# A change to a kernel

A Trainium2 kernel in raw Bass. Each change is traced through the code before it is run; then its result is given, and at the end why.

## The inputs

From the reference program:

~~~python
kernel_name = 'mk_xattn_ffn_d1_seqx_r8_72e220'
~~~

The reference program's inputs, by name, type and shape:

~~~text
x: float32 [64, 64, 128]
ctx_1024: float32 [64, 64, 128]
mask_BxS2_ff1: float32 [64, 64]
L0_xattn_wq: float32 [128, 128]
L0_xattn_wk: float32 [128, 128]
L0_xattn_wv: float32 [128, 128]
L0_xattn_ln_gamma: float32 [128]
L0_xattn_ln_beta: float32 [128]
L0_xattn_dense_w: float32 [128, 128]
L0_xattn_dense_b: float32 [128]
L0_ffn_ln1_g: float32 [128]
L0_ffn_ln1_b: float32 [128]
L0_ffn_ln2_g: float32 [128]
L0_ffn_ln2_b: float32 [128]
L0_ffn_Wq: float32 [128, 128]
L0_ffn_bq: float32 [128]
L0_ffn_Wk: float32 [128, 128]
L0_ffn_bk: float32 [128]
L0_ffn_Wv: float32 [128, 128]
L0_ffn_bv: float32 [128]
L0_ffn_Wp: float32 [128, 128]
L0_ffn_bp: float32 [128]
L0_ffn_gate_W: float32 [128, 8]
L0_ffn_gate_b: float32 [8]
L0_ffn_exp_W1: float32 [8, 128, 512]
L0_ffn_exp_b1: float32 [8, 512]
L0_ffn_exp_W2: float32 [8, 512, 128]
L0_ffn_exp_b2: float32 [8, 128]
~~~

## The kernel

This version passes the check below. Parts that the changes do not touch are left out, as marked.

~~~python
from contextlib import ExitStack
import concourse.bass as bass
from concourse import mybir
ALU = mybir.AluOpType
ACT = mybir.ActivationFunctionType
AX = mybir.AxisListType
F32 = mybir.dt.float32
F32R = mybir.dt.float32r
BF16 = mybir.dt.bfloat16
U32 = mybir.dt.uint32
I32 = mybir.dt.int32
P = 128
LANES = (0, 1)
EPS_X = 1e-5
EPS_K = 1e-6
EPS_A = 1e-6
MASKED = -1e30
def xattn_attention_moe(nc: bass.Bass, a, out):
    B, S, D = a["x"].shape
    HEADS = 16
    HD = D // HEADS
    TILES = B * S // P
    T = 4
    N = T * P
    GROUPS = TILES // T
    E, _, H = a["L0_ffn_exp_W1"].shape
    CH = H // P
    BPT = P // S
    HG = HEADS // 2
    UNITS = 2 * T
    SCALE = float(HD) ** -0.5
    TOKENS = B * S
    ROW = D + 2
    BLOCKS = (2 * TOKENS + E * (P - 1)) // P
    SPARE = E * TOKENS
    RING = 8
    PAIRS = 2 * TOKENS
# ... lines 38 to 44 left out
    with ExitStack() as ctx:
        def sb(name, shape, dt=F32):
            return ctx.enter_context(nc.sbuf_tensor(name, shape, dt))
        def lanes(name, shape, dt=F32):
            return [sb(f"{name}{u}", shape, dt) for u in LANES]
        def sems(names):
            return [ctx.enter_context(nc.semaphore(n)) for n in names.split()]
        bank = [ctx.enter_context(nc.psum_tensor(f"bank{k}", [P, 512], F32)) for k in range(8)]
        score_bank, probT_bank, pv_bank, front_bank, end_bank = bank[0:2], bank[2], bank[3], bank[4:7], bank[7]
        ident = sb("ident", [P, P])
# ... lines 55 to 66 left out
        before = sb("before", [P, P], BF16)
        ones_bf = sb("ones_bf", [P, P], BF16)
        row0 = sb("row0", [P, T, 2])
        blank = sb("blank", [P, ROW])
# ... lines 71 to 194 left out
        def col(v):
            return v.rearrange("(p o) -> p o", o=1)
        def row(v):
            return v.rearrange("(o n) -> o n", o=1)
        def t4(ap):
            return ap.rearrange("p (t d) -> p t d", t=T)
        def over_d(ap):
            return ap.unsqueeze(2).broadcast_to([P, ap.shape[1], D])
        def over_t(ap):
            return ap.unsqueeze(1).broadcast_to([ap.shape[0], T, ap.shape[1]])
        def half(b):
            return slice(b * S, b * S + S)
# ... lines 207 to 223 left out
        def schedule(eng, opening, front, slot, finish):
            def beat(k, u):
                fixed = isinstance(k, int)
                nxt = None if fixed and k + 1 >= GROUPS else (k + 1, 1 - u)
                later = None if fixed and k + 2 >= GROUPS else (k + 2, u)
                prev = None if fixed and k < 1 else (k - 1, 1 - u)
                routed = None if fixed and k < 2 else (k - 2, u)
                for n in range(UNITS):
                    slot(n, (k, u), nxt, later, prev, routed)
            opening(0, 0)
            front(0, 0)
            opening(1, 1)
            beat(0, 0)
            beat(1, 1)
            with eng.Fori(0, GROUPS // 2 - 2) as r:
                beat(2 * r + 2, 0)
                beat(2 * r + 3, 1)
            for k in range(GROUPS - 2, GROUPS):
                beat(k, k % 2)
            finish(GROUPS - 1, 1)
        sorted_dram = nc.dram_tensor("sorted_rows", (SPARE + GROUPS * P, ROW), F32, kind="Internal").ap()
        sorted_v = sorted_dram.rearrange("(m p) c -> p m c", p=P)
        result_dram = nc.dram_tensor("result_rows", (PAIRS, D), F32, kind="Internal").ap()
        result_v = result_dram.rearrange("(j g p t) d -> g j p t d", j=2, g=GROUPS, t=T)
        send_w = [send[u][:, :, :, D + 1] for u in LANES]
        send_i = [send[u][:, :, :, D].bitcast(U32) for u in LANES]
        with nc.Block() as block:
            @block.sync
            def _(sp):
                for dst, src in weights:
                    sp.dma_start(dst, src).then_inc(w_loaded, 16)
                def load(u, group):
                    sp.dma_start(c_sb[u][:, :, :], ctx_v[group]).then_inc(c_loaded[u], 16)
                    sp.dma_start(x_sb[u][:, :, :], x_v[group]).then_inc(x_loaded[u], 16)
                    sp.dma_start(em[u][:, :], em_v[group], allow_slow_non_contiguous=True).then_inc(m_loaded[u], 16)
                for u in LANES:
                    load(u, u)
                for e in range(E):
                    sp.dma_start(w2[:, e, :, :], w2_v[e]).then_inc(moe_loaded, 16)
                    sp.dma_start(b1[:, e, :], b1_v[:, e, :], allow_slow_non_contiguous=True).then_inc(moe_loaded, 16)
                sp.dma_start(b2[:, :, :].rearrange("p e d -> p (e d)"),
                             a["L0_ffn_exp_b2"].rearrange("e d -> (e d)").rearrange("(o n) -> o n", o=1)
                             .broadcast_to([P, E * D])).then_inc(moe_loaded, 16)
                with sp.Fori(0, GROUPS // 2 - 1) as r:
                    for u in LANES:
                        k = 2 * r + u
                        sp.wait_ge(cT_ps, k + 1)
                        sp.wait_ge(em2_ok, k + 1)
                        sp.wait_ge(emb_ok, k + 1)
                        sp.wait_ge(xpb_ok, k + 1)
                        sp.wait_ge(xn_ok, k + 1)
                        load(u, k + 2)
                for u in LANES:
                    sp.wait_ge(scattered[u], GROUPS // 2 * 2 * T * 16)
                sp.wait_ge(table_ok, 1)
                def load_block(i, s):
                    turn, turn4 = (i - s) // RING, (i - s % 4) // 4
                    expert = sp.value_load(expert_of[0:1, bass.ds(i, 1)], min_val=0, max_val=E - 1)
                    place_of = sp.value_load(row_of[0:1, bass.ds(i, 1)], min_val=0, max_val=SPARE + (GROUPS - 1) * P)
                    if not (isinstance(i, int) and i < RING):
                        sp.wait_ge(returned[s], turn * 16)
                    sp.dma_start(rows[s][:, :], sorted_dram[bass.ds(place_of, P), :]).then_inc(row_loaded[s], 16)
                    if not (isinstance(i, int) and i < 4):
                        sp.wait_ge(mid_ps, 2 * i - 6)
                    sp.dma_start(w1[s % 4][:, :], a["L0_ffn_exp_W1"][bass.ds(expert, 1)].rearrange("o p h -> (o p) h"))\
                      .then_inc(w1_loaded[s % 4], 16)
                for i in range(RING):
                    load_block(i, i)
                with sp.Fori(1, BLOCKS // RING) as r:
                    for s in range(RING):
                        load_block(r * RING + s, s)
                for i in range(BLOCKS // RING * RING, BLOCKS):
                    load_block(i, i % RING)
                for s in range(RING):
                    sp.wait_ge(returned[s], ((BLOCKS - 1 - s) // RING + 1) * 16)
                for g in range(GROUPS):
                    for j in range(2):
                        sp.dma_start(first[2 * g + j], result_v[g][j]).then_inc(y_loaded[g], 16)
                for g in range(GROUPS):
                    sp.wait_ge(out_ok, g + 1)
                    sp.dma_start(out_v[g], acc[:, g, :, :]).then_inc(stored, 16)
                sp.wait_ge(stored, 16 * GROUPS)
            @block.tensor
            def _(pe):
                F0, F1, F2 = front_bank
                def per_tile(psum, lhsT, rhs):
                    for t in range(T):
                        last = pe.matmul(t4(psum[:, :])[:, t, :], lhsT[:, t * P:t * P + P], rhs, start=True, stop=True)
                    return last
                def transposes(psum, src):
                    for t in range(T):
                        last = pe.transpose(t4(psum[:, :])[:, t, :], src[:, t, :], ident[:, :])
                    return last
                def context_T(k, u):
                    pe.wait_ge(c_loaded[u], (k // 2 + 1) * 16)
                    if isinstance(k, int) and k == 1:
                        pe.wait_ge(xT_ok, 1)
                    elif not (isinstance(k, int) and k < 3):
                        pe.wait_ge(lg_ok, k - 2)
                    transposes(end_bank, c_sb[u]).then_inc(cT_ps, 1)
                def x_T(k):
                    pe.wait_ge(xn_ok, k + 1)
                    pe.wait_ge(cT_ok, k + 1)
                    transposes(end_bank, xn).then_inc(xT_ps, 1)
                def project_k(k):
                    pe.wait_ge(cT_ok, k + 1)
                    if not (isinstance(k, int) and k == 0):
                        pe.wait_ge(kf_ok, k)
                    per_tile(F1, cT, wx[:, 1, :]).then_inc(k_ps, 1)
                def project_q(k):
                    pe.wait_ge(xT_ok, k + 1)
                    if not (isinstance(k, int) and k == 0):
                        pe.wait_ge(qbd_ok, 2 * k)
                    per_tile(F2, xnT, wx[:, 0, :]).then_inc(q_ps, 1)
                def project_v(k):
                    if not (isinstance(k, int) and k == 0):
                        pe.wait_ge(vbd_ok, k)
                    per_tile(F0, cT, wx[:, 2, :]).then_inc(v_ps, 1)
                def q_T(k):
                    pe.wait_ge(qn_ok, k + 1)
                    transposes(F2, qn).then_inc(qT_ps, 1)
                def key_sums(k):
                    pe.wait_ge(kp_ok, k + 1)
                    pe.wait_ge(emb_ok, k + 1)
                    pe.wait_ge(vn_ok, k + 1)
                    for t in range(T):
                        last = pe.matmul(F0[:, t * BPT:t * BPT + BPT], kp[:, t, :], emb[:, t, :], start=True, stop=True)
                    last.then_inc(ks_ps, 1)
                def key_values(k):
                    pe.wait_ge(vp_ok, k + 1)
                    pe.wait_ge(qr_ok, k + 1)
                    for b in range(BPT):
                        for t in range(T):
                            last = pe.matmul(t4(front_bank[1 + b][:, :])[:, t, :], kp[half(b), t, :],
                                             vp[half(b), t, :], start=True, stop=True)
                    last.then_inc(kv_ps, 1)
# ... lines 360 to 370 left out
                def attention_T(k):
                    pe.wait_ge(att_ok, k + 1)
                    for part in range(2):
                        for n4 in range(4):
                            last = pe.transpose((F2, F0)[part][:, n4 * P:n4 * P + P],
                                                att[:, part, n4 * P:n4 * P + P], ident[:, :])
                    last.then_inc(aT_ps, 1)
                def dense(k):
                    pe.wait_ge(aT_ok, k + 1)
                    pe.matmul(t4(F1[:, :]), ones_r[:, :], over_t(db_hi[:, :]), start=True, stop=True)
                    pe.matmul(t4(F1[:, :]), ones_r[:, :], over_t(db_lo[:, :]), start=False, stop=True,
                              skip_group_check=True)
                    for t in range(T):
                        last = pe.matmul(t4(F1[:, :])[:, t, :], xnT[:, t * P:t * P + P], wx[:, 3, :],
                                         start=False, stop=True, skip_group_check=True)
                    last.then_inc(o_ps, 1)
                def h_T(k):
                    pe.wait_ge(h_ok, k + 1)
                    transposes(F0, hn).then_inc(hT_ps, 1)
                def project_self(k):
                    pe.wait_ge(hT_ok, k + 1)
                    h = h1T[:, :, :].rearrange("p t n -> p (t n)")
                    pe.matmul(F1[:, :], wf[:, 1, :], h, start=True, stop=True).then_inc(kf_ps, 1)
                    pe.matmul(F2[:, :], wf[:, 0, :], h, start=True, stop=True).then_inc(qf_ps, 1)
                    per_tile(F0, h, wf[:, 2, :]).then_inc(vf_ps, 1)
                def scores(k, u, n):
                    if n == 0:
                        pe.wait_ge(qbd_ok, 2 * k + 1)
                        pe.wait_ge(km0_ok, k + 1)
                    else:
                        if n == 1:
                            pe.wait_ge(qbd_ok, 2 * k + 2)
                        pe.wait_ge(km_ok, k * (UNITS - 1) + n)
                    bank_n = score_bank[n % 2]
                    pe.matmul(bank_n[:, :], ident_bf[:, :], causal[:, :].unsqueeze(1).broadcast_to([P, HG, S]),
                              start=True, stop=False)
                    pe.matmul(bank_n[:, :], qbd[u][:, n % 2, n // 2, :], km[n % 2][:, :, :],
                              start=False, stop=True).then_inc(s_ps, 1)
                def subtract_max(k, n):
                    pe.wait_ge(mx_ok, k * UNITS + (n + 1))
                    pe.matmul(score_bank[n % 2][:, :], neg_ident[:, :],
                              mx[:, n % 2, :].unsqueeze(2).broadcast_to([P, HG, S]),
                              start=False, stop=True, skip_group_check=True).then_inc(sm_ps, 1)
                def probs_T(k, n):
                    pe.wait_ge(p_ok, k * UNITS + (n + 1))
                    for j in range(4):
                        last = pe.transpose(probT_bank[:, j * P:j * P + P], pr[:, n % 2, j * P:j * P + P], ident[:, :])
                    last.then_inc(pT_ps, 1)
                def probs_values(k, u, n):
                    t = n // 2
                    pe.wait_ge(pT_ok, k * UNITS + (n + 1))
                    if n == 0:
                        pe.wait_ge(vbd_ok, k + 1)
                    if n % 2 == 0 and not (isinstance(k, int) and k * T + t == 0):
                        pe.wait_ge(y_ok, k * T + t)
                    W = 2 * BPT * (HD + 1)
                    for j in range(4):
                        hp = (n % 2) * 4 + j
                        last = pe.matmul(pv_bank[:, hp * W:hp * W + W].rearrange("p (b c) -> p b c", b=BPT),
                                         pT[:, j, :], vbd[u][:, t, :, hp, :], start=True, stop=True)
                    last.then_inc(pv_ps, 1)
                def y_T(k, u):
                    pe.wait_ge(y_ok, (k + 1) * T)
                    opened = k + 3
                    pe.wait_ge(xT_ok, min(opened, GROUPS) if isinstance(k, int) else opened)
                    if not (isinstance(k, int) and k == 0):
                        pe.wait_ge(lg_ok, k)
                    transposes(end_bank, y[u]).then_inc(yT_ps, 1)
                def project_out(k):
                    pe.wait_ge(yT_ok, k + 1)
                    per_tile(end_bank, yT, wf[:, 3, :]).then_inc(f_ps, 1)
                def a_T(k, u):
                    pe.wait_ge(a_ok, k + 1)
                    transposes(end_bank, send[u][:, :, 0, 0:D]).then_inc(aT2_ps, 1)
                def gate_logits(k):
                    pe.wait_ge(h2T_ok, k + 1)
                    lg = end_bank[:, 0:T * E].rearrange("p (t e) -> p t e", t=T)
                    pe.matmul(lg, ones_row[:, :], over_t(gb_row[:, :]), start=True, stop=True)
                    for t in range(T):
                        last = pe.matmul(lg[:, t, :], hgT[:, t, :], gate_w[:, :], start=False, stop=True,
                                         skip_group_check=True)
                    last.then_inc(lg_ps, 1)
                def ranks(k):
                    pe.wait_ge(picked_ok, k + 1)
                    pe.wait_ge(seen_ok, k + 1)
                    if not (isinstance(k, int) and k == 0):
                        pe.wait_ge(rank_ok, k)
                    rk = pv_bank[:, 288:288 + T * E].rearrange("p (t e) -> p t e", t=T)
                    pe.matmul(rk, before[:, :], picked[:, :, :], start=True, stop=True)
                    for n in range(1, T):
# ... lines 461 to 464 left out
                def opening(k, u):
                    context_T(k, u)
                    x_T(k)
                def front(k, u):
                    project_k(k)
                    project_q(k)
                    project_v(k)
                    q_T(k)
                    key_sums(k)
                    key_values(k)
                    linear_attention(k, 0)
                    linear_attention(k, 1)
                    attention_T(k)
                    dense(k)
                    h_T(k)
                    project_self(k)
                def slot(n, unit, nxt, later, prev, routed):
                    k, u = unit
                    if n == 0:
                        scores(k, u, 0)
                    subtract_max(k, n)
                    if n + 1 < UNITS:
                        if not (isinstance(k, int) and k * UNITS + n == 0):
                            pe.wait_ge(p_ok, k * UNITS + n)
                        scores(k, u, n + 1)
                    if routed and n == 2:
                        ranks(routed[0])
                    if n >= 1:
                        probs_values(k, u, n - 1)
                    if prev:
                        if n == 0:
                            y_T(*prev)
                        if n == 1:
                            project_out(prev[0])
                        if n == 6:
                            gate_logits(prev[0])
                    if nxt:
                        if n == 0:
                            project_k(nxt[0])
                            project_q(nxt[0])
                        if n == 3:
                            q_T(nxt[0])
                        if n == 4:
                            linear_attention(nxt[0], 0)
                        if n == 5:
                            attention_T(nxt[0])
                    if later and n == 7:
                        context_T(*later)
                    probs_T(k, n)
                    if nxt:
                        if n == 0:
                            project_v(nxt[0])
                        if n == 3:
                            key_sums(nxt[0])
                            key_values(nxt[0])
                        if n == 4:
                            linear_attention(nxt[0], 1)
                        if n == 5:
                            dense(nxt[0])
                    if prev and n == 5:
                        a_T(*prev)
                    if n == UNITS - 1:
                        probs_values(k, u, n)
                    if later and n == 7:
                        x_T(later[0])
                    if nxt and n == 7:
                        h_T(nxt[0])
                        project_self(nxt[0])
                def finish(k, u):
                    y_T(k, u)
                    project_out(k)
                    ranks(k - 1)
                    a_T(k, u)
                    gate_logits(k)
                    ranks(k)
                    pe.wait_ge(seen_ok, k + 2)
                    pe.matmul(pv_bank[0:1, 320:320 + E], ones_bf[:, 0:1], seen_bf[:, :], start=True, stop=True)\
                      .then_inc(count_ps, 1)
                pe.wait_ge(consts, 1)
                pe.wait_ge(w_ready, 1)
                schedule(pe, opening, front, slot, finish)
                turned, hidden, result = bank[0:2], (bank[2], bank[4], bank[5], bank[6]), (bank[3], bank[7])
                def rows_T(i, s):
                    pe.wait_ge(row_loaded[s], ((i - s) // RING + 1) * 16)
                    if not (isinstance(i, int) and i < 2):
                        pe.wait_ge(rT_ok, i - 1)
                    pe.transpose(turned[s % 2][:, 0:P], rows[s][:, 0:D], ident[:, :]).then_inc(rT_ps, 1)
                def middle(i, s):
                    pe.wait_ge(rT_ok, i + 1)
                    pe.wait_ge(w1_loaded[s % 4], ((i - s % 4) // 4 + 1) * 16)
                    if not (isinstance(i, int) and i < 2):
                        pe.wait_ge(mid_ok, CH * (i - 1))
                    for c in range(CH):
                        last = pe.matmul(hidden[2 * (s % 2) + c // 2][:, c % 2 * P:c % 2 * P + P],
                                         w1[s % 4][:, c * P:c * P + P], hT[s % 2][:, :], start=True, stop=True)
                        if c % 2:
                            last.then_inc(mid_ps, 1)
                def output(i, s):
                    expert = pe.value_load(expert_of[0:1, bass.ds(i, 1)], min_val=0, max_val=E - 1)
                    if not (isinstance(i, int) and i < 2):
                        pe.wait_ge(y2_ok, i - 1)
                    for c in range(CH):
                        pe.wait_ge(mid_ok, CH * i + c + 1)
                        last = pe.matmul(result[s % 2][:, 0:D], mid[s % 2][:, c, :],
                                         w2[:, bass.ds(expert, 1), c, :].rearrange("p o d -> p (o d)"),
                                         start=c == 0, stop=c == CH - 1)
                    last.then_inc(y2_ps, 1)
                def block_of(i, s):
                    fixed = isinstance(i, int)
                    if not (fixed and i + 1 >= BLOCKS):
                        middle(i + 1, (s + 1) % RING)
                    if not (fixed and i + 2 >= BLOCKS):
                        rows_T(i + 2, (s + 2) % RING)
                    output(i, s)
# ... lines 579 to 591 left out
            def _(act):
                A = nc.scalar.activation
                F0, F1, F2 = front_bank
                def copy_cT(k):
                    act.wait_ge(cT_ps, k + 1)
                    if not (isinstance(k, int) and k == 0):
                        act.wait_ge(v_ps, k)
                    nc.scalar.copy(cT[:, :], end_bank[:, :]).then_inc(cT_ok, 1)
                def copy_xT(k):
                    act.wait_ge(xT_ps, k + 1)
                    if not (isinstance(k, int) and k == 0):
                        act.wait_ge(o_ps, k)
                    nc.scalar.copy(xnT[:, :], end_bank[:, :]).then_inc(xT_ok, 1)
                def squares(k):
                    for w, src, ready in ((1, F1, k_ps), (0, F2, q_ps), (2, F0, v_ps)):
                        act.wait_ge(ready, k + 1)
                        last = A(sq[:, w, :], src[:, :], ACT.Square)
                    last.then_inc(sq_ok, 1)
                def q_relu(k):
                    act.wait_ge(qT_ps, k + 1)
                    A(qp[:, :], F2[:, :], ACT.Relu, bias=cols[:, BX], scale=cols[:, GX]).then_inc(qr_ok, 1)
                def copy_aT(k):
                    act.wait_ge(aT_ps, k + 1)
                    for part in range(2):
                        last = nc.scalar.copy(
                            xnT[:, part * 256:part * 256 + 256].rearrange("p (b h n) -> p n b h", b=4, n=4),
                            (F2, F0)[part][:, :].rearrange("p (n b x h) -> p n b x h", n=4, b=4, x=2)[:, :, :, 0, :])
                    last.then_inc(aT_ok, 1)
                def square_o(k):
                    act.wait_ge(o_ps, k + 1)
                    A(sq[:, 0, :], F1[:, :], ACT.Square).then_inc(o2_ok, 1)
                def copy_hT(k):
                    act.wait_ge(hT_ps, k + 1)
                    A(h1T[:, :, :], t4(F0[:, :]), ACT.Identity, bias=cols[:, B1], scale=cols[:, G1]).then_inc(hT_ok, 1)
                def keys(k, u):
                    act.wait_ge(kf_ps, k + 1)
                    for g in range(2):
                        for b in range(BPT):
                            last = A(kb[u][half(b), g, :].rearrange("p (t s) -> p t s", t=T),
                                     F1[half(g), :].rearrange("p (t b s) -> p t b s", t=T, b=BPT)[:, :, b, :],
                                     ACT.Identity, bias=cols[half(g), BK])
                        last.then_inc((kb0_ok, kf_ok)[g], 1)
                def exp_scores(k, n):
                    act.wait_ge(sm_ps, k * UNITS + (n + 1))
                    A(pr[:, n % 2, :], score_bank[n % 2][:, :], ACT.Exp).then_inc(p_ok, 1)
                def copy_pT(k, n):
                    act.wait_ge(pT_ps, k * UNITS + (n + 1))
                    if not (isinstance(k, int) and k * UNITS + n == 0):
                        act.wait_ge(pv_ps, k * UNITS + n)
                    nc.scalar.copy(pT[:, :, :], probT_bank[:, :].rearrange("p (j q) -> p j q", j=4)).then_inc(pT_ok, 1)
                def copy_yT(k):
                    act.wait_ge(yT_ps, k + 1)
                    nc.scalar.copy(yT[:, :], end_bank[:, :]).then_inc(yT_ok, 1)
                def copy_h2T(k):
                    act.wait_ge(aT2_ps, k + 1)
                    A(hgT[:, :, :], t4(end_bank[:, :]), ACT.Identity, bias=cols[:, B2], scale=cols[:, G2])\
                        .then_inc(h2T_ok, 1)
                def second_copy(k, u):
                    act.wait_ge(a_ok, k + 1)
                    nc.scalar.copy(send[u][:, :, 1, 0:D], send[u][:, :, 0, 0:D]).then_inc(copied_ok, 1)
                def exp_gap(k):
                    act.wait_ge(dl_ok, k + 1)
                    A(dlt[:, :], dlt[:, :], ACT.Exp).then_inc(e_ok, 1)
                def opening(k, u):
                    copy_cT(k)
                    copy_xT(k)
                def front(k, u):
                    squares(k)
                    q_relu(k)
                    copy_aT(k)
                    square_o(k)
                    copy_hT(k)
                    keys(k, u)
                def slot(n, unit, nxt, later, prev, routed):
                    k, u = unit
                    exp_scores(k, n)
                    if nxt and n == 3:
                        q_relu(nxt[0])
                    if nxt and n == 5:
                        copy_aT(nxt[0])
                    if later and n == 7:
                        copy_cT(later[0])
                    if prev and n == 0:
                        copy_yT(prev[0])
                    copy_pT(k, n)
                    if nxt:
                        if n == 0:
                            squares(nxt[0])
                        if n == 5:
                            square_o(nxt[0])
                    if prev:
                        if n == 5:
                            copy_h2T(prev[0])
                        if n == 6:
                            second_copy(*prev)
                        if n == 7:
                            exp_gap(prev[0])
                    if later and n == 7:
                        copy_xT(later[0])
                    if nxt and n == 7:
                        copy_hT(nxt[0])
                        keys(*nxt)
                def finish(k, u):
                    copy_yT(k)
                    copy_h2T(k)
                    second_copy(k, u)
                    exp_gap(k)
                act.wait_ge(blank_ok, 1)
                for n in range(RING):
                    step = (SPARE // P + GROUPS) // RING
                    act.dma_start(sorted_v[:, n * step:n * step + step, :],
                                  blank[:, :].unsqueeze(1).broadcast_to([P, step, ROW])).then_inc(filled, 16)
                act.wait_ge(consts, 1)
                act.wait_ge(w_ready, 1)
                schedule(act, opening, front, slot, finish)
                hidden = (bank[2], bank[4], bank[5], bank[6])
                def gelu(i, s):
                    expert = act.value_load(expert_of[0:1, bass.ds(i, 1)], min_val=0, max_val=E - 1)
                    if not (isinstance(i, int) and i < 2):
                        act.wait_ge(y2_ps, i - 1)
                    for c in range(CH):
                        if c % 2 == 0:
                            act.wait_ge(mid_ps, 2 * i + c // 2 + 1)
                        A(mid[s][:, c, :], hidden[2 * s + c // 2][:, c % 2 * P:c % 2 * P + P], ACT.Gelu,
                          bias=b1[:, bass.ds(expert, 1), c]).then_inc(mid_ok, 1)
                act.wait_ge(table_ok, 1)
                act.wait_ge(moe_loaded, (2 * E + 1) * 16)
                gelu(0, 0)
                gelu(1, 1)
                with act.Fori(1, BLOCKS // 2) as r:
                    for s in range(2):
                        gelu(2 * r + s, s)
# ... lines 724 to 726 left out
            def _(pool):
                G = nc.gpsimd
                steps = [0]
                def step(ins):
                    steps[0] += 1
                    ins.then_inc(setup, 1)
                    pool.wait_ge(setup, steps[0])
                def keep(ap, fill, compare, base, pattern, channel):
                    step(G.affine_select(out=ap, in_=ap, compare_op=compare, fill=fill, base=base,
                                         pattern=pattern, channel_multiplier=channel))
# ... lines 737 to 745 left out
                G.iota(blank[:, D:D + 1].bitcast(I32), pattern=[[0, 1]], base=PAIRS, channel_multiplier=1)\
                 .then_inc(blank_ok, 1)
                for j in range(2):
                    step(G.iota(row0[:, :, j], pattern=[[1, T]], base=j * TOKENS, channel_multiplier=T,
# ... lines 750 to 773 left out
                G.memset(xpb[:, 0, 0:1], 0.0).then_inc(consts, 1)
                def inv_sqrt(dst, src, n):
                    return G.tensor_tensor(dst, src, minus_half[:, 0:n], ALU.pow)
                def x_scale(k):
                    pool.wait_ge(x_var, k + 1)
                    inv_sqrt(x_rs[:, :], x_ve[:, :], T).then_inc(x_rstd, 1)
                def x_and_mask(k, u):
                    pool.wait_ge(m_loaded[u], (k // 2 + 1) * 16)
                    G.tensor_tensor(em2[:, :], em[u][:, :], em[u][:, :], ALU.mult).then_inc(em2_ok, 1)
                    pool.wait_ge(x_loaded[u], (k // 2 + 1) * 16)
                    if not (isinstance(k, int) and k == 0):
                        pool.wait_ge(x1_ok, k)
                    G.tensor_tensor(xpb[:, :, :], x_sb[u][:, :, :], over_t(beta_b[:, :]), ALU.add).then_inc(xpb_ok, 1)
                def qkv_scale(k):
                    pool.wait_ge(ss_ok, k + 1)
                    inv_sqrt(rs[:, :], ve[:, :], 3 * T).then_inc(qkv_rstd, 1)
                def values(k):
                    pool.wait_ge(vn_ok, k + 1)
                    pool.wait_ge(em2_ok, k + 1)
                    G.tensor_tensor(vp[:, :, :], vp[:, :, :], over_t(gamma_b[:, :]), ALU.mult).then_inc(value_step, 1)
                    pool.wait_ge(value_step, 2 * k + 1)
                    G.tensor_tensor(vp[:, :, :], vp[:, :, :], over_t(beta_b[:, :]), ALU.add).then_inc(value_step, 1)
                    pool.wait_ge(value_step, 2 * k + 2)
                    G.tensor_tensor(vp[:, :, :], vp[:, :, :], over_d(em2[:, :]), ALU.mult).then_inc(vp_ok, 1)
                def o_scale(k):
                    pool.wait_ge(oss_ok, k + 1)
                    inv_sqrt(rs[:, 0:T], ve[:, 0:T], T).then_inc(o_rstd, 1)
                def zh_scale(k):
                    pool.wait_ge(z_var, k + 1)
                    inv_sqrt(rs[:, 0:2 * T], ve[:, 0:2 * T], 2 * T).then_inc(z_rstd, 1)
                def z_bias(k, u):
                    pool.wait_ge(z_ok, k + 1)
                    G.tensor_tensor(zed[u][:, :, :], zed[u][:, :, :], over_t(bp_b[:, :]), ALU.add).then_inc(zb_ok, 1)
                def head_keys(k, u, n):
                    if n == 1:
                        pool.wait_ge(kf_ok, k + 1)
                    if not (isinstance(k, int) and k * UNITS + n < 2):
                        pool.wait_ge(s_ps, k * UNITS + (n - 1))
                    t = n // 2
                    G.tensor_tensor(km[n % 2][:, :, :],
                                    kb[u][:, n % 2, t * S:t * S + S].unsqueeze(1).broadcast_to([P, HG, S]),
                                    head8[:, :].unsqueeze(2).broadcast_to([P, HG, S]), ALU.mult).then_inc(km_ok, 1)
                def a_scale(k):
                    pool.wait_ge(a_var, k + 1)
                    inv_sqrt(e_rs[:, :], e_ve[:, :], T).then_inc(a_rstd, 1)
                def keep_residual(k, u):
                    pool.wait_ge(xa_ok, k + 1)
                    G.tensor_tensor(acc[:, k, :, :], x1[u][:, :, :], xa[:, :, :], ALU.add).then_inc(res_ok, 1)
                def scatter(k, u, j):
                    if j == 0:
                        pool.wait_ge(filled, RING * 16)
                        pool.wait_ge(slot_ok, k + 1)
                        pool.wait_ge(copied_ok, k + 1)
                    for t in range(T // 2 * (j % 2), T // 2 * (j % 2) + T // 2):
                        G.indirect_dma_start(
                            out=sorted_dram, out_offset=bass.IndirectOffsetOnAxis(ap=slot_u[u][:, j // 2, t:t + 1], axis=0),
                            in_=send[u][:, t, j // 2, :], in_offset=None).then_inc(scattered[u], 16)
                def opening(k, u):
                    x_scale(k)
                def front(k, u):
                    x_and_mask(k, u)
                    qkv_scale(k)
                    values(k)
                    o_scale(k)
                    zh_scale(k)
                    head_keys(k, u, 1)
                def slot(n, unit, nxt, later, prev, routed):
                    k, u = unit
                    for unit_n in {0: (2,), 1: (3,), 3: (6,), 4: (7,)}.get(n, ()):
                        head_keys(k, u, unit_n)
                    if prev and n == 3:
                        a_scale(prev[0])
                        keep_residual(*prev)
                    if n == 0:
                        z_bias(k, u)
                    if later and n == 5:
                        x_scale(later[0])
                    if nxt:
                        if n == 0:
                            x_and_mask(*nxt)
                        if n == 1:
                            qkv_scale(nxt[0])
                        if n == 2:
                            values(nxt[0])
                    if n == 1:
                        head_keys(k, u, 4)
                    if n == 2:
                        head_keys(k, u, 5)
                    if nxt:
                        if n == 5:
                            o_scale(nxt[0])
                        if n == 6:
                            zh_scale(nxt[0])
                        if n == 7:
                            head_keys(*nxt, 1)
                    if routed and n >= 4:
                        scatter(*routed, n - 4)
                def finish(k, u):
                    a_scale(k)
                    keep_residual(k, u)
                    for j in range(4):
                        scatter(k - 1, 1 - u, j)
                    for j in range(4):
                        scatter(k, u, j)
                schedule(pool, opening, front, slot, finish)
                def send_back(i, s):
                    pool.wait_ge(back_ok, i + 1)
                    G.indirect_dma_start(
                        out=result_dram, out_offset=bass.IndirectOffsetOnAxis(ap=rows[s][:, D:D + 1].bitcast(U32), axis=0),
                        in_=back[s % 4][:, :], in_offset=None, bounds_check=PAIRS - 1, oob_is_err=False).then_inc(returned[s], 16)
# ... lines 884 to 886 left out
            def _(dve):
                V = nc.vector
                F0, F1, F2 = front_bank
                def moments(src, st, out):
                    for t in range(T):
                        V.bn_stats(st[:, t, :], src[:, t, :])
                    dve.drain()
                    for t in range(T):
                        last = V.bn_aggr(out[:, t, :], st[:, t, :])
                    return last
                def normalize(dst, src, m, r):
                    for t in range(T):
                        last = V.tensor_scalar(dst[:, t, :], src[:, t, :], m[:, t, 0:1], r[:, t:t + 1],
                                               ALU.subtract, ALU.mult)
                    return last
                def x_moments(k, u):
                    dve.wait_ge(x_loaded[u], (k // 2 + 1) * 16)
                    moments(x_sb[u], stats, mv).then_inc(xs_b, 1)
                    dve.wait_ge(xs_b, k + 1)
                    V.tensor_scalar(x_ve[:, :], mv[:, :, 1], EPS_X, None, ALU.add).then_inc(x_var, 1)
                def x_normal(k, u):
                    dve.wait_ge(x_rstd, k + 1)
                    if not (isinstance(k, int) and k == 0):
                        dve.wait_ge(xT_ps, k)
                    normalize(xn, x_sb[u], mv, x_rs).then_inc(xn_ok, 1)
                def mask_columns(k, u):
                    dve.wait_ge(m_loaded[u], (k // 2 + 1) * 16)
                    V.tensor_tensor(emb[:, :, :], em[u][:, :].unsqueeze(2).broadcast_to([P, T, BPT]),
                                    batch2[:, :].unsqueeze(1).broadcast_to([P, T, BPT]), ALU.mult).then_inc(emb_ok, 1)
                def qkv_sums(k):
                    dve.wait_ge(sq_ok, k + 1)
                    V.tensor_reduce(ss[:, :], sq[:, :, :].rearrange("p w (t d) -> p (w t) d", t=T), AX.X,
                                    ALU.add).then_inc(sum_ok, 1)
                    dve.wait_ge(sum_ok, k + 1)
                    V.tensor_scalar(ve[:, :], ss[:, :], 1.0 / D, EPS_A, ALU.mult, ALU.add).then_inc(ss_ok, 1)
                def qkv_normal(k):
                    dve.wait_ge(qkv_rstd, k + 1)
                    for w, src, dst, ok in ((0, F2, qn, qn_ok), (2, F0, vp, vn_ok), (1, F1, kp, kn_ok)):
                        V.tensor_tensor(dst[:, :, :], t4(src[:, :]), over_d(rs[:, w * T:w * T + T]), ALU.mult)\
                            .then_inc(ok, 1)
                def keys_affine(k):
                    dve.wait_ge(kn_ok, k + 1)
                    V.tensor_tensor(kp[:, :, :], kp[:, :, :], over_t(gamma_b[:, :]), ALU.mult).then_inc(key_step, 1)
                    dve.wait_ge(key_step, 2 * k + 1)
                    V.tensor_tensor(kp[:, :, :], kp[:, :, :], over_t(beta_b[:, :]), ALU.add).then_inc(key_step, 1)
                    dve.wait_ge(key_step, 2 * k + 2)
                    V.tensor_scalar(kp[:, :, :], kp[:, :, :], 0.0, EPS_K, ALU.max, ALU.add).then_inc(kp_ok, 1)
                def q_eps(k):
                    dve.wait_ge(qr_ok, k + 1)
                    V.tensor_scalar(qp[:, :], qp[:, :], EPS_K, None, ALU.add).then_inc(qp_ok, 1)
                def key_values(k):
                    dve.wait_ge(ks_ps, k + 1)
                    V.tensor_tensor(
                        kvz[:, :, :, HD, 0:HEADS].rearrange("p t b h -> p (t b) h"),
                        F0[:, 0:T * BPT].unsqueeze(2).broadcast_to([P, T * BPT, HEADS]),
                        head16[:, :].unsqueeze(1).broadcast_to([P, T * BPT, HEADS]), ALU.mult)
                    dve.wait_ge(kv_ps, k + 1)
                    for b in range(BPT):
                        last = V.tensor_tensor(
                            kvz[:, :, b, 0:HD, 0:HEADS].rearrange("p t d h -> p t h d"),
                            front_bank[1 + b][:, :].rearrange("p (t h d) -> p t h d", t=T, h=HEADS),
                            head16[:, :].unsqueeze(1).unsqueeze(3).broadcast_to([P, T, HEADS, HD]), ALU.mult)
                    last.then_inc(kvz_ok, 1)
# ... lines 950 to 962 left out
                def o_sums(k):
                    dve.wait_ge(o2_ok, k + 1)
                    V.tensor_reduce(ss[:, 0:T], t4(sq[:, 0, :]), AX.X, ALU.add).then_inc(osum_ok, 1)
                    dve.wait_ge(osum_ok, k + 1)
                    V.tensor_scalar(ve[:, 0:T], ss[:, 0:T], 1.0 / D, EPS_A, ALU.mult, ALU.add).then_inc(oss_ok, 1)
# ... lines 968 to 983 left out
                def h_normal(k, u):
                    dve.wait_ge(z_rstd, k + 1)
                    normalize(hn, x1[u], x1_mv, rs[:, T:2 * T]).then_inc(h_ok, 1)
                def z_normal(k, u):
                    dve.wait_ge(z_rstd, k + 1)
                    normalize(zed[u], x1[u], x1_mv, rs).then_inc(z_ok, 1)
                def unit0_keys(k, u):
                    dve.wait_ge(kb0_ok, k + 1)
                    if not (isinstance(k, int) and k == 0):
                        dve.wait_ge(s_ps, k * UNITS - 1)
                    V.tensor_tensor(km[0][:, :, :], kb[u][:, 0, 0:S].unsqueeze(1).broadcast_to([P, HG, S]),
                                    head8[:, :].unsqueeze(2).broadcast_to([P, HG, S]), ALU.mult).then_inc(km0_ok, 1)
                def queries(k, u):
                    dve.wait_ge(qf_ps, k + 1)
                    for g in range(2):
                        for b in range(BPT):
                            last = V.tensor_scalar(
                                qbd[u][half(b), g, :, b * S:b * S + S],
                                F2[half(g), :].rearrange("p (t b s) -> p t b s", t=T, b=BPT)[:, :, b, :],
                                cols[half(g), BQ], SCALE, ALU.add, ALU.mult)
                        last.then_inc(qbd_ok, 1)
                def self_values(k, u):
                    dve.wait_ge(vf_ps, k + 1)
                    for odd in range(2):
                        for b in range(BPT):
                            last = V.tensor_tensor(
                                vbd[u][half(odd), :, b, :, odd * (HD + 1):odd * (HD + 1) + HD],
                                F0[half(b), :].rearrange("p (t h o d) -> p t h o d", t=T, o=2, d=HD)[:, :, :, odd, :],
                                bv_b[half(b), :].rearrange("p (h o d) -> p h o d", o=2, d=HD)[:, :, odd, :]
                                .unsqueeze(1).broadcast_to([S, T, HG, HD]), ALU.add)
                    last.then_inc(vbd_ok, 1)
                def score_max(k, n):
                    dve.wait_ge(s_ps, k * UNITS + (n + 1))
                    if not (isinstance(k, int) and k * UNITS + n < 2):
                        dve.wait_ge(sm_ps, k * UNITS + (n - 1))
                    V.tensor_reduce(mx[:, n % 2, :], score_bank[n % 2][:, :].rearrange("p (h k) -> p h k", h=HG),
                                    AX.X, ALU.max).then_inc(mx_ok, 1)
# ... lines 1021 to 1032 left out
                def project_out(k, u):
                    dve.wait_ge(f_ps, k + 1)
                    dve.wait_ge(zb_ok, k + 1)
                    if not (isinstance(k, int) and k == 0):
                        dve.wait_ge(res_ok, k)
                    V.tensor_tensor(xa[:, :, :], t4(end_bank[:, :]), zed[u][:, :, :], ALU.add).then_inc(xa_ok, 1)
                    dve.wait_ge(xa_ok, k + 1)
                    moments(xa, e_stats, e_mv).then_inc(as_b, 1)
                    dve.wait_ge(as_b, k + 1)
                    V.tensor_scalar(e_ve[:, :], e_mv[:, :, 1], EPS_X, None, ALU.add).then_inc(a_var, 1)
                def a_normal(k, u):
                    dve.wait_ge(a_rstd, k + 1)
                    if not (isinstance(k, int) and k < 2):
                        dve.wait_ge(scattered[u], (k - u) // 2 * 2 * T * 16)
                    normalize(send[u][:, :, 0, 0:D], xa, e_mv, e_rs).then_inc(a_ok, 1)
                def copy_logits(k):
                    dve.wait_ge(lg_ps, k + 1)
                    V.tensor_copy(logits[:, :, :], end_bank[:, 0:T * E].rearrange("p (t e) -> p t e", t=T))\
                        .then_inc(lg_ok, 1)
# ... lines 1052 to 1078 left out
                def slots(k, u):
                    dve.wait_ge(rank_ps, k + 1)
                    V.tensor_tensor(rank[:, :, :], pv_bank[:, 288:288 + T * E].rearrange("p (t e) -> p t e", t=T),
                                    over_t(region[:, :]), ALU.add).then_inc(rank_ok, 1)
                    V.tensor_reduce(added[:, :], picked[:, :, :].rearrange("p t e -> p e t"), AX.X, ALU.add).then_inc(slot_step, 1)
                    V.tensor_scalar(row0[:, :, :], row0[:, :, :], float(N), None, ALU.add)
                    dve.wait_ge(rank_ok, k + 1)
                    V.tensor_tensor(hot[:, :, :, :].rearrange("p j t e -> p j (t e)"),
                                    hot[:, :, :, :].rearrange("p j t e -> p j (t e)"),
# ... lines 1088 to 1096 left out
                def opening(k, u):
                    x_moments(k, u)
                    x_normal(k, u)
                def front(k, u):
# ... lines 1101 to 1111 left out
                    queries(k, u)
                def slot(n, unit, nxt, later, prev, routed):
                    k, u = unit
                    if n == 0:
                        score_max(k, 0)
                        self_values(k, u)
                    if n + 1 < UNITS:
                        score_max(k, n + 1)
                    if routed and n == 2:
                        dve.wait_ge(pv_ps, k * UNITS + n)
                        slots(*routed)
                    if n % 2 == 0 and n:
                        attended(k, u, n - 1)
                    if n == 0:
                        z_normal(k, u)
                    if prev:
                        if n == 3:
                            project_out(*prev)
                        if n == 4:
                            a_normal(*prev)
                        if n == 6:
                            copy_logits(prev[0])
                    if later:
                        if n == 5:
                            x_moments(*later)
                        if n == 7:
                            x_normal(*later)
                    if nxt:
                        if n == 0:
                            mask_columns(*nxt)
                        if n == 1:
                            qkv_sums(nxt[0])
                        if n == 2:
                            qkv_normal(nxt[0])
                            keys_affine(nxt[0])
                        if n == 3:
                            q_eps(nxt[0])
                        if n == 4:
                            divide(nxt[0])
                        if n == 6:
                            residual(*nxt)
                    if prev and n == 7:
                        top_two(prev[0])
                    if nxt and n == 7:
                        h_normal(*nxt)
                    if n == UNITS - 1:
                        attended(k, u, n)
                    if prev and n == 7:
                        gates(*prev)
                    if nxt:
                        if n == 3:
                            key_values(nxt[0])
                        if n == 5:
                            o_sums(nxt[0])
                        if n == 7:
                            unit0_keys(*nxt)
                            queries(*nxt)
                def finish(k, u):
                    project_out(k, u)
                    slots(k - 1, 1 - u)
                    a_normal(k, u)
                    copy_logits(k)
                    top_two(k)
                    gates(k, u)
                    slots(k, u)
                def then(n):
                    dve.wait_ge(table, n)
                def block_table():
                    dve.wait_ge(count_ps, 1)
                    V.tensor_tensor(full[:, :, :], pv_bank[0:1, 320:320 + E].unsqueeze(2).broadcast_to([1, E, T * GROUPS]),
                                    steps128[:, :].unsqueeze(1).broadcast_to([1, E, T * GROUPS]), ALU.is_gt).then_inc(table, 1)
                    then(1)
                    V.tensor_reduce(n_blocks[:, :], full[:, :, :], AX.X, ALU.add).then_inc(table, 1)
# ... lines 1185 to 1191 left out
                    V.tensor_tensor(past[:, :, :], block_i[:, :].unsqueeze(2).broadcast_to([1, BLOCKS, E]),
                                    last_block[:, :].unsqueeze(1).broadcast_to([1, BLOCKS, E]), ALU.is_ge).then_inc(table, 1)
                    then(6)
                    V.tensor_reduce(block_e[:, :], past[:, :, :], AX.X, ALU.add).then_inc(table, 1)
# ... lines 1196 to 1217 left out
                V.tensor_reduce(db_sum[:, :], db_raw[:, :], AX.X, ALU.add)
                V.tensor_scalar(neg_ident[:, :], ident[:, :], -1.0, None, ALU.mult).then_inc(centred, 1)
                dve.wait_ge(centred, 1)
                V.tensor_scalar(w_sum[:, :], w_sum[:, :], -1.0 / D, None, ALU.mult)
# ... lines 1222 to 1232 left out
                def turn(i, s):
                    dve.wait_ge(rT_ps, i + 1)
                    if not (isinstance(i, int) and i < 2):
                        dve.wait_ge(mid_ps, 2 * i - 2)
                    V.tensor_scalar(hT[s % 2][:, :], turned[s % 2][:, 0:P], cols[:, G2], cols[:, B2], ALU.mult, ALU.add)\
                        .then_inc(rT_ok, 1)
# ... lines 1239 to 1271 left out
_INS = ['x', 'ctx_1024', 'mask_BxS2_ff1', 'L0_xattn_wq', 'L0_xattn_wk', 'L0_xattn_wv', 'L0_xattn_ln_gamma',
# ... lines 1273 to 1276 left out
def kernel(**inputs):
# ... lines 1278 to 1283 left out
    for name in _INS:
        arr = _np.ascontiguousarray(inputs[name])
        arrays[f"in_{name}_dram"] = arr
        args[name] = nc.dram_tensor(f"in_{name}_dram", arr.shape, _mybir.dt.from_np(arr.dtype), kind="ExternalInput").ap()
    out = nc.dram_tensor("out_0_dram", (64, 64, 128), _mybir.dt.float32, kind="ExternalOutput").ap()
# ... lines 1289 to 1292 left out
~~~

## The check

Each version is built for the chip and then run in the instruction-level simulator with its race detector on. The run must end, and the outputs must be finite and agree with the reference within bounds. A version can fail by a data race, a semaphore race, a deadlock, NaN or inf, wrong values, a read of memory that it has not written, or a refusal by the build. The simulator fills memory that was never written with NaN and refuses most reads of bytes that still belong to an earlier tile.

## Change 1, to the kernel above

~~~diff
--- before.py
+++ after.py
@@ -242,7 +242,8 @@
                 beat(k, k % 2)
             finish(GROUPS - 1, 1)
         sorted_dram = nc.dram_tensor("sorted_rows", (SPARE + GROUPS * P, ROW), F32, kind="Internal").ap()
-        sorted_v = sorted_dram.rearrange("(m p) c -> p m c", p=P)
+        sorted_v = sorted_dram[0:SPARE, :].rearrange("(e g q p) c -> g p e q c", e=E, g=GROUPS, q=T)
+        spare_v = sorted_dram[SPARE:SPARE + GROUPS * P, :].rearrange("(m p) c -> p m c", p=P)
         result_dram = nc.dram_tensor("result_rows", (PAIRS, D), F32, kind="Internal").ap()
         result_v = result_dram.rearrange("(j g p t) d -> g j p t d", j=2, g=GROUPS, t=T)
         send_w = [send[u][:, :, :, D + 1] for u in LANES]
@@ -256,8 +257,15 @@
                     sp.dma_start(c_sb[u][:, :, :], ctx_v[group]).then_inc(c_loaded[u], 16)
                     sp.dma_start(x_sb[u][:, :, :], x_v[group]).then_inc(x_loaded[u], 16)
                     sp.dma_start(em[u][:, :], em_v[group], allow_slow_non_contiguous=True).then_inc(m_loaded[u], 16)
+                def fill(group):
+                    for e in range(E):
+                        sp.dma_start(sorted_v[group][:, e, :, :], blank[:, :].unsqueeze(1).broadcast_to([P, T, ROW]))\
+                          .then_inc(filled, 16)
                 for u in LANES:
                     load(u, u)
+                sp.wait_ge(blank_ok, 1)
+                for u in LANES:
+                    fill(u)
                 for e in range(E):
                     sp.dma_start(w2[:, e, :, :], w2_v[e]).then_inc(moe_loaded, 16)
                     sp.dma_start(b1[:, e, :], b1_v[:, e, :], allow_slow_non_contiguous=True).then_inc(moe_loaded, 16)
@@ -273,9 +281,12 @@
                         sp.wait_ge(xpb_ok, k + 1)
                         sp.wait_ge(xn_ok, k + 1)
                         load(u, k + 2)
+                        fill(k + 2)
+                sp.dma_start(spare_v, blank[:, :].unsqueeze(1).broadcast_to([P, GROUPS, ROW])).then_inc(filled, 16)
                 for u in LANES:
                     sp.wait_ge(scattered[u], GROUPS // 2 * 2 * T * 16)
                 sp.wait_ge(table_ok, 1)
+                sp.wait_ge(filled, (GROUPS * E + 1) * 16)
                 def load_block(i, s):
                     turn, turn4 = (i - s) // RING, (i - s % 4) // 4
                     expert = sp.value_load(expert_of[0:1, bass.ds(i, 1)], min_val=0, max_val=E - 1)
@@ -696,11 +707,6 @@
                     copy_h2T(k)
                     second_copy(k, u)
                     exp_gap(k)
-                act.wait_ge(blank_ok, 1)
-                for n in range(RING):
-                    step = (SPARE // P + GROUPS) // RING
-                    act.dma_start(sorted_v[:, n * step:n * step + step, :],
-                                  blank[:, :].unsqueeze(1).broadcast_to([P, step, ROW])).then_inc(filled, 16)
                 act.wait_ge(consts, 1)
                 act.wait_ge(w_ready, 1)
                 schedule(act, opening, front, slot, finish)
@@ -821,7 +827,8 @@
                     G.tensor_tensor(acc[:, k, :, :], x1[u][:, :, :], xa[:, :, :], ALU.add).then_inc(res_ok, 1)
                 def scatter(k, u, j):
                     if j == 0:
-                        pool.wait_ge(filled, RING * 16)
+                        pool.wait_ge(filled, E * 16)
+                        pool.wait_ge(filled, (k + 1) * E * 16)
                         pool.wait_ge(slot_ok, k + 1)
                         pool.wait_ge(copied_ok, k + 1)
                     for t in range(T // 2 * (j % 2), T // 2 * (j % 2) + T // 2):
~~~

### Trace

1. The hunks, in order.
 - DRAM views: `sorted_v` becomes a view of rows 0..SPARE as `g p e q c`; the new `spare_v` covers rows SPARE onward.
 - SP opening: new `fill(group)`, E DMAs each adding 16 to `filled`; a wait on `blank_ok`; then `fill(0)` and `fill(1)`.
 - SP loop: `fill(k + 2)` after each `load(u, k + 2)`. After the loop, one DMA to `spare_v`, and a later wait `filled >= (GROUPS * E + 1) * 16`.
 - ACT: the wait on `blank_ok` and the eight filling DMAs go.
 - Pool `scatter`: `filled >= RING*16` becomes `filled >= E * 16` followed by `filled >= (k + 1) * E * 16`.

2. Sizes. The output is (64, 64, 128), so B=64, S=64, D=128, TOKENS=4096, TILES=32, GROUPS=8, N=512, ROW=130. The ranks in `pv_bank` run from 288 for T*E columns and the counts start at 320, so T*E is at most 32. E=8 fits this and is used for the numbers below; the argument needs only E of at least 1. SPARE = 32768.

3. Shape of the views. `(e g q p)` factors as 8*8*4*128 = 32768, equal to SPARE. `sorted_v[group][:, e, :, :]` is [128, 4, 130], and the source `blank` broadcasts to [P, T, ROW], the same shape. `spare_v` is [128, 8, 130] for 1024 rows, matched by the [P, GROUPS, ROW] source. A repeated source is legal, and each destination names every row once. The partition dimension is outermost on the SBUF side. Nothing is wrong with the shapes.

4. Is every row filled? `fill(0)` and `fill(1)` are fixed. The loop `sp.Fori(0, GROUPS // 2 - 1)` has r=0,1,2: r=0 fills 2 and 3, r=1 fills 4 and 5, r=2 fills 6 and 7. That gives 8 groups times 8 experts = 64 DMAs plus one spare, so `filled` ends at 65*16 = 1040. The last SP wait asks (64+1)*16 = 1040. Readers through `load_block` therefore come after every fill, and after the `scattered` waits.

5. Is `blank` ready? The DMA engine reads `blank` after `sp.wait_ge(blank_ok, 1)`, raised by `G.iota(blank[:, D:D + 1]...)`. The initial writes of its other columns stand in lines left out; the removed ACT DMAs relied on the same signal, and its producer is not altered. ACT loses only that wait and no longer reads `blank`; `consts` and `w_ready` remain there.

6. Could SP's new wait close a cycle? It stands after the weight loads and both lanes' first loads. The printed Pool setup before `blank_ok` waits only on its own `setup`; some of the setup lines are left out. Pool's `scatter(k)` runs in the beat of k+2 for k up to 5, and its fill was issued after `load(u, k)`, which that front needed anyway. For k=6 and k=7 in `finish`, fill(6) and fill(7) were issued at r=2. No cycle shows.

7. Which fill must precede which scatter? Expert e begins at row e*TOKENS, as SPARE and the view suggest; the lines that compute `slot_u` are partly left out. With ranks growing group by group, group k can place at most 512 rows per expert, so after group k the ranks lie below (k+1)*512. Thus `scatter(k)` may touch the rows of fills 0..k and needs all of those landed. A fill of a later group touches higher ranks, so it does not meet this scatter.

8. Does `pool.wait_ge(filled, (k + 1) * E * 16)` prove fills 0..k landed? At k=0 both waits ask 128. SP issues fill(0) and fill(1) back to back with no wait between: 16 DMAs, 256 increments in all. So 128 is the count of fill(0) only if no increment from fill(1) comes before the last of fill(0).

9. Does the queue give that order? Each fill has 128 as its slowest dimension on both sides, so each runs on 16 engines, and each engine posts its own +1. The Trainium skill's DMA page states that completion is not FIFO per issuing engine, and that two DMAs in flight sharing one semaphore can let a later DMA's early engine completions satisfy the wait for the earlier one. Concretely, fifteen engines may finish 8 DMAs of fill(0) and start on fill(1), giving 120+8 = 128, while the sixteenth has posted none. The strongly ordered write binds one engine's data only, so it does not help here.

10. Does some other chain order the fills before the scatter? By beat 2 SP has issued load(0,2), so fill(0) and fill(1) were issued earlier. But SP's loop waits name `cT_ps`, `em2_ok`, `emb_ok`, `xpb_ok`, `xn_ok`; none names `filled`. SP's only wait on it is the final 1040. Issuing is ordered; completion is not.

11. A middle trip, k=3: the wait asks 4*128 = 512. It runs in beat 5, by when SP has issued fills through 5 and possibly 6 or 7, with none acknowledged. Increments of fills 4 and 5 can stand in for missing ones of fill 3. The preceding wait for 128 adds nothing. For k=7 the wait asks 1024 of 1040, and the spare DMA's 16 can replace 16 of the fills.

12. Contrast with the other semaphores. `c_loaded[u]`, `row_loaded[s]` and `w1_loaded[s % 4]` are split by lane or slot, and their refills follow consumption. The removed code waited `RING * 16`, the whole total of `filled`, so no increment was spare. The change turns a total into partial thresholds on a shared count.

13. The consequence on data would be a scatter landing before the blank fill of the same row, both DRAM writes without order. That pair rests on the ambiguous wait, so the wait itself is the first thing met: at `scatter(0)`, on any schedule, the increments of fill(1) are unordered with the wait for 128. Timing makes actual overwriting unlikely, since the fills are issued beats earlier, so wrong values are not the expected form.

14. Weighing: shapes, coverage, `blank` and the final wait hold. The partial waits on `filled` do not identify which DMAs landed. A semaphore race is expected at the first scatter, ahead of the data race it implies. The remaining doubt is whether the detector treats one queue's increments as ordered.

Verdict before the run: it fails with a semaphore race (chance of passing: 14 in 100).

### Result

The version failed with a semaphore race.

~~~text
SemaphoreRace: Pool (I-5336) waits for semaphore $205 filled >= 1024, which can be met by SP (I-204) (incremented it to 912), SP (I-209) (incremented it to 928), SP (I-214) (incremented it to 944), SP (I-219) (incremented it to 960), SP (I-224) (incremented it to 976), SP (I-229) (incremented it to 992), SP (I-234) (incremented it to 1008), SP (I-239) (incremented it to 1024) and also by SP (I-209) (incremented it to 928), SP (I-214) (incremented it to 944), SP (I-219) (incremented it to 960), SP (I-224) (incremented it to 976), SP (I-229) (incremented it to 992), SP (I-234) (incremented it to 1008), SP (I-239) (incremented it to 1024), SP (I-242) (incremented it to 1040): on hardware the wait may pass after either.
~~~

## Trying a fix

Step 11 found this at k=7. The Pool wait is `filled >= 1024`; SP I-204 to I-239 (912 to 1024) are `fill(7)`, and I-242 (1040) is the spare DMA. A repair must order I-242 behind all 64 fills; waiting on SP keeps both thresholds.

~~~diff
--- before.py
+++ after.py
@@ -283,4 +283,5 @@
                         load(u, k + 2)
                         fill(k + 2)
+                sp.wait_ge(filled, GROUPS * E * 16)
                 sp.dma_start(spare_v, blank[:, :].unsqueeze(1).broadcast_to([P, GROUPS, ROW])).then_inc(filled, 16)
                 for u in LANES:
~~~

At the new wait only 1024 has been issued, so it needs every fill; the spare increment then follows everything that Pool's 1024 counts. Earlier scatters appear covered by later loads, whose completion follows the fills on each engine. The wait depends only on issued DMAs, so no deadlock appears. The total stays 1040. The doubt is a data race between an indirect scatter and a later fill, if ranges are judged for the whole tensor. Chance of passing: 77 in 100.

The patched version passed the check.

The run confirms that one wait on SP ahead of the spare DMA satisfies the check, though the patched version was not run on a chip. It cures the fault: when SP's wait passes, all 64 fills have landed and the spare has not been issued, so no increment of the spare can help to meet Pool's wait for 1024 before they have landed. It gives up the overlap of the spare DMA with the last fills; the rest of the change stays. The forecast's cover for earlier scatters by later loads was not tested alone. Its "must order I-242 behind all 64 fills" is too strict: issuing the spare DMA after Pool's wait for 1024, or giving it a semaphore of its own, would also keep its increment out of that wait; neither was run.

## Why change 1 failed

The Trainium skill's DMA page gives the rule: completion is not FIFO per issuing engine, and DMAs in flight on one semaphore can meet each other's wait. Unless another wait already proves that the counted DMAs have landed, an increment that a wait on DMAs does not count must be ordered after the wait or after the increments it counts.

Before the change, `RING * 16` was the whole total of `filled`, so no increment was surplus.

A chip can be harmed: a blank row landing after the scatter into it would erase the pair stored there. How often that happens is not run.

The trace in hindsight. The rule in step 9 decided it, and step 11 named the exact pair: "the spare DMA's 16 can replace 16 of the fills".

Steps 13 and 14 place the report wrongly, "at `scatter(0)`" and "at the first scatter"; it came at k = 7, in `finish`. Steps 9 to 11 miss a chain for the earlier scatters. `load(0, 2)` is issued after `fill(0)` and `fill(1)`, and Pool waits for its `x_loaded` in beat 1, before `scatter(0)`. That load's strongly ordered increment lands on each engine after the fills issued earlier there. So step 9's "it does not help here", step 10's "completion is not", step 11's claim for k = 3 that fills 4 and 5 can stand in for fill 3, and step 13's "unordered with the wait for 128" fail if the loads use all 16 engines, which is likely but rests on left-out views. The same holds through k = 6, where `load(1, 7)` follows `fill(6)`. No load follows `fill(7)`.

Step 2's E = 8 agrees with (8*8+1)*16 = 1040. Step 7 rests on left-out lines for `slot_u`. The DRAM overwrite of step 13 is not run; in the patched version the wait at k = 7 proves that `fill(7)` has landed.

For this wait the result answers step 14's doubt: issue from SP alone did not make the spare's increment ordered after those of `fill(7)`.

To carry over. When a wait asks for less than the full total of a shared DMA semaphore, check every increment that it does not count. Unless that increment is ordered after the wait or after the increments that the wait counts, or another wait already proves that the counted DMAs have landed, the threshold does not identify which DMAs have landed.
